# A change to a kernel

A Trainium2 kernel in Tile for eight cores. Each change is traced through the code before it is run; then its result is given, and at the end why.

## The inputs

From the reference program:

~~~python
kernel_name = 'mk_xattn_ffn_d1_seqx_r4_040e11'
~~~

The reference program's inputs, by name, type and shape, before any split over the cores:

~~~text
x: bfloat16 [128, 128, 256]
ctx_1024: bfloat16 [128, 128, 256]
L0_xattn_Wq: bfloat16 [256, 256]
L0_xattn_bq: bfloat16 [256]
L0_xattn_Wk: bfloat16 [256, 256]
L0_xattn_bk: bfloat16 [256]
L0_xattn_Wv: bfloat16 [256, 256]
L0_xattn_bv: bfloat16 [256]
L0_xattn_Wo: bfloat16 [256, 256]
L0_xattn_bo: bfloat16 [256]
L0_ffn_router_w: bfloat16 [32, 256]
L0_ffn_router_b: bfloat16 [32]
L0_ffn_weights1: bfloat16 [32, 256, 64]
L0_ffn_bias1: bfloat16 [32, 64]
L0_ffn_weights2: bfloat16 [32, 64, 256]
L0_ffn_bias2: bfloat16 [32, 256]
~~~

## The kernel

This version passes the check below.

~~~python
import numpy as np
import ml_dtypes
import concourse.bass as bass
import concourse.tile as tile
from concourse import mybir
from concourse.libnrt import PhysicalAddress
from concourse.replica_groups import get_dma_mask_from_physical, logical_to_physical_core_id
BF = mybir.dt.bfloat16
F32 = mybir.dt.float32
I32 = mybir.dt.int32
AF = mybir.ActivationFunctionType
ALU = mybir.AluOpType
AX = mybir.AxisListType
P = 128
T = 16
D = 256
E = 32
G = 4
PHASES = ((0, 12, 128), (12, 16, 64))
XROWS = 8192
ALLC = ("core_a", "core_b", "hbm")
def input_shard_spec():
    return {"x": (ALLC, None, None), "ctx_1024": (ALLC, None, None)}
def _np_bf(a):
    return np.ascontiguousarray(np.asarray(a, dtype=np.float32).astype(ml_dtypes.bfloat16))
def kernel(tc, ins, outs):
    nc = tc.nc
    out = outs[0]
    x, ctx = ins["x"], ins["ctx_1024"]
    ident_d = nc.inline_tensor(_np_bf(np.eye(P)), name="c_ident")
    tri_d = nc.inline_tensor(_np_bf(np.triu(np.ones((P, P)), 1)), name="c_tri")
    par = (np.arange(P) // 16) % 2
    mask_d = nc.inline_tensor(np.stack([par == 0, par == 1], 1).astype(np.float32), name="c_mask")
    sel = np.zeros((P, P), np.float32)
    sel[0] = 1
    sel[64] = 1
    sel_d = nc.inline_tensor(_np_bf(sel), name="c_sel")
    sel64 = np.zeros((P, P), np.float32)
    sel64[0, :64] = 1
    sel64[64, 64:] = 1
    sel64_d = nc.inline_tensor(_np_bf(sel64), name="c_sel64")
    eb = np.stack([np.arange(E) * 128, np.arange(E) * 64])
    ebase_d = nc.inline_tensor(np.tile(eb[None], (P, 1, 1)).astype(np.float32), name="c_ebase")
    with (
        tc.sbuf_pool(name="const", bufs=1) as ap,
        tc.sbuf_pool(name="wk", bufs=2) as wk,
        tc.psum_pool(name="psS", bufs=2) as psS,
        tc.psum_pool(name="psA", bufs=1) as psA,
        tc.psum_pool(name="psM", bufs=3) as psM,
    ):
        xs = [nc.dram_tensor("xs_scratch%d" % k, (XROWS, D), BF) for k in range(2)]
        ys = [nc.dram_tensor("ys_scratch%d" % k, (XROWS, D), BF) for k in range(2)]
        ident = ap.tile([P, P], BF, name="ident")
        tri = ap.tile([P, P], BF, name="tri")
        ones = ap.tile([P, P], BF, name="ones")
        selt = ap.tile([P, P], BF, name="selt")
        selt64 = ap.tile([P, P], BF, name="selt64")
        mask = ap.tile([P, 2], F32, name="mask")
        ebase = ap.tile([P, 2, E], F32, name="ebase")
        w1 = ap.tile([P, E, 2, 64], BF, name="w1")
        w2 = ap.tile([P, 16, D], BF, name="w2")
        b2p = ap.tile([P, 16, D], BF, name="b2p")
        b1t = ap.tile([P, 16], F32, name="b1t")
        b1b = ap.tile([P, 16], BF, name="b1b")
        x2 = ap.tile([P, T, D], BF, name="x2")
        destf = ap.tile([P, T], F32, name="destf")
        desti = ap.tile([P, T], I32, name="desti")
        land = [ap.tile([P, 7, G * D], BF, name="land%d" % g) for g in range(4)]
        x_sb = ap.tile([P, T, D], BF, name="x_sb")
        c_sb = ap.tile([P, T, D], BF, name="c_sb")
        zt = ap.tile([P, 4 * D], BF, name="zt")
        nc.sync.dma_start(ident[:], ident_d[:, :])
        wsb = {}
        for n in ("Wq", "Wk", "Wv", "Wo"):
            wsb[n] = ap.tile([P, 2, D], BF, name="w_" + n)
        def ldw(eng, n):
            eng.dma_start(wsb[n][:], ins["L0_xattn_" + n][:, :].rearrange("(k p) d -> p k d", p=P))
        def ldx(g, n=G):
            s = slice(g * G, g * G + n)
            nc.sync.dma_start(x_sb[:, s, :], x[s, :, :].rearrange("b p d -> p b d"))
        def ldc(g, n=G):
            s = slice(g * G, g * G + n)
            nc.scalar.dma_start(c_sb[:, s, :], ctx[s, :, :].rearrange("b p d -> p b d"))
        ldx(0)
        ldc(0)
        ldw(nc.sync, "Wq")
        ldw(nc.scalar, "Wk")
        ldw(nc.scalar, "Wv")
        rw_sb = ap.tile([E, D], BF, name="rw_sb")
        nc.scalar.dma_start(rw_sb[:], ins["L0_ffn_router_w"][:, :])
        cols = {}
        cbt = ap.tile([P, 4, 2], BF, name="cbt")
        cft = ap.tile([P, 4, 2], F32, name="cft")
        for k, n in enumerate(("bq", "bk", "bv", "bo")):
            nc.gpsimd.dma_start(cbt[:, k, :], ins["L0_xattn_" + n][:].rearrange("(k p) -> p k", p=P))
            cols[n] = cft[:, k, :]
        nc.gpsimd.dma_start(mask[:], mask_d[:, :])
        ldw(nc.sync, "Wo")
        bo_bc = ap.tile([P, D], BF, name="bo_bc")
        nc.sync.dma_start(bo_bc[:], ins["L0_xattn_bo"][:].partition_broadcast(P))
        ldx(1)
        ldc(1)
        ldx(2)
        ldc(2)
        ldx(3)
        ldc(3)
        rb_bc = ap.tile([P, E], BF, name="rb_bc")
        nc.sync.dma_start(rb_bc[:], ins["L0_ffn_router_b"][:].partition_broadcast(P))
        nc.gpsimd.dma_start(tri[:], tri_d[:, :])
        nc.gpsimd.dma_start(ebase[:], ebase_d[:, :, :])
        mh = ap.tile([P, T], F32, name="mh")
        nc.vector.memset(mh[:], -0.5)
        nc.vector.memset(ones[:], 1.0)
        nc.vector.memset(zt[:], 0.0)
        V = ap.tile([P, T, 16, 17], BF, name="V")
        nc.vector.memset(V[:, :, :, 16:17], 1.0)
        nc.gpsimd.memset(b2p[:], 0.0)
        R = ap.tile([P, T + 2, E], BF, name="R")
        nc.vector.memset(R[:], 0.0)
        def late_loads():
            for k, n in ((0, 8), (1, 4)):
                nc.sync.dma_start(
                    xs[k][0 : n * 512, :].rearrange("(q p f) d -> p q (f d)", p=P, f=4),
                    zt[:].unsqueeze(1).to_broadcast([P, n, 4 * D]),
                )
            nc.sync.dma_start(w1[:], ins["L0_ffn_weights1"][:, :, :].rearrange("e (p k) h -> p e k h", k=2))
            for q in range(2):
                nc.sync.dma_start(
                    w2[64 * q : 64 * q + 64, :, :],
                    ins["L0_ffn_weights2"][:, :, :].rearrange("(j q) h d -> q h j d", q=2)[q],
                )
                nc.sync.dma_start(
                    b2p[64 * q : 64 * q + 1, :, :],
                    ins["L0_ffn_bias2"][:, :].rearrange("(j q) d -> q j d", q=2)[q : q + 1],
                )
                nc.sync.dma_start(
                    b1b[64 * q : 64 * q + 64, :],
                    ins["L0_ffn_bias1"][:, :].rearrange("(j q) h -> q h j", q=2)[q],
                )
            nc.sync.dma_start(selt[:], sel_d[:, :])
            nc.sync.dma_start(selt64[:], sel64_d[:, :])
        wqT = ap.tile([P, 2, D], BF, name="wqT")
        wkT = ap.tile([P, 2, D], BF, name="wkT")
        wvT = ap.tile([P, 2, D], BF, name="wvT")
        woR = ap.tile([P, 2, D + E], BF, name="woR")
        rwT = ap.tile([P, 2, 2, E], BF, name="rwT")
        bop = ap.tile([P, D + E], BF, name="bop")
        bof = ap.tile([P, D + E], F32, name="bof")
        sel2 = ap.tile([P, P], BF, name="sel2")
        nc.gpsimd.memset(sel2[:], 0.0)
        nc.gpsimd.memset(sel2[0:1, :], 1.0)
        nc.gpsimd.memset(sel2[32:33, :], 1.0)
        nc.gpsimd.memset(bop[:], 0.0)
        rbf = ap.tile([P, E], F32, name="rbf")
        bqs = ap.tile([P, 2], F32, name="bqs")
        Z = ap.tile([P, T, E], F32, name="Z")
        mv1 = ap.tile([P, T, 2], F32, name="mv1")
        mv2 = ap.tile([P, T, 2], F32, name="mv2")
        rs1 = ap.tile([P, T], F32, name="rs1")
        sd1 = ap.tile([P, T], F32, name="sd1")
        nm1 = ap.tile([P, T], F32, name="nm1")
        rs2 = ap.tile([P, T], F32, name="rs2")
        sd2 = ap.tile([P, T], F32, name="sd2")
        nm2 = ap.tile([P, T], F32, name="nm2")
        M = ap.tile([P, T, E], BF, name="M")
        def mm(shape, dt):
            return psM.tile(shape, dt, name="mm")
        gb = [dict() for _ in range(4)]
        def ln1_stats(t):
            st = wk.tile([P, 6], F32, name="st")
            nc.vector.bn_stats(st[:], x_sb[:, t, :])
            nc.vector.bn_aggr(mv1[:, t, :], st[:])
        def ln1_a(g):
            ts = slice(g * G, g * G + G)
            ve = wk.tile([P, G], F32, name="ve1")
            nc.vector.tensor_scalar(ve[:], mv1[:, ts, 1], 1e-5, None, ALU.add)
            nc.gpsimd.tensor_tensor(rs1[:, ts], ve[:], mh[:, 0:G], ALU.pow)
        def ln1_b(g):
            ts = slice(g * G, g * G + G)
            eng = nc.vector if g < 2 else nc.gpsimd
            gb[g]["xn"] = wk.tile([P, G, D], BF, name="xn")
            for i in range(G):
                t = g * G + i
                eng.tensor_scalar(gb[g]["xn"][:, i, :], x_sb[:, t, :], mv1[:, t, 0:1], rs1[:, t : t + 1], ALU.subtract, ALU.mult)
        def ln1_c(g):
            ts = slice(g * G, g * G + G)
            nc.vector.scalar_tensor_tensor(sd1[:, ts], mv1[:, ts, 1], 1e-5, rs1[:, ts], ALU.add, ALU.mult)
        def tr(g, nm):
            src = gb[g]["xn"][:] if nm == "xnT" else c_sb[:, g * G : g * G + G, :]
            pt = mm([P, 2, G, P], BF)
            for dk in range(2):
                for i in range(G):
                    nc.tensor.transpose(pt[:, dk, i, :], src[:, i, dk * P : dk * P + P], ident[:])
            d = wk.tile([P, 2, G * P], BF, name=nm)
            nc.vector.tensor_copy(d[:], pt[:].rearrange("p k a b -> p k (a b)"))
            gb[g][nm] = d
        def qk(g, p):
            b = gb[g]
            if p == 0:
                b["qT"] = wk.tile([P, 2, 512], BF, name="qT")
                b["kT"] = [wk.tile([P, 2, 512], BF, name="kT%d" % q) for q in range(2)]
            pk = mm([P, 512], F32)
            for dk in range(2):
                nc.tensor.matmul(pk[:], wkT[:, dk, p * P : p * P + P], b["cT"][:, dk, :], start=dk == 0, stop=dk == 1)
            kk = wk.tile([P, 512], BF, name="kk")
            nc.scalar.activation(kk[:], pk[:], AF.Identity, bias=cols["bk"][:, p : p + 1])
            pq = mm([P, 512], F32)
            for dk in range(2):
                nc.tensor.matmul(pq[:], wqT[:, dk, p * P : p * P + P], b["xnT"][:, dk, :], start=dk == 0, stop=dk == 1)
            nc.scalar.activation(b["qT"][:, p, :], pq[:], AF.Identity, bias=bqs[:, p : p + 1])
            for q in range(2):
                nc.vector.tensor_scalar(b["kT"][q][:, p, :], kk[:], mask[:, q : q + 1], None, ALU.mult)
        def vz(g, a0):
            b = gb[g]
            pv = mm([P, 2, D], F32)
            for a in range(2):
                i = a0 * 2 + a
                for dk in range(2):
                    nc.tensor.matmul(pv[:, a, :], b["cT"][:, dk, i * P : i * P + P], wvT[:, dk, :], start=dk == 0, stop=dk == 1)
            t = g * G + a0 * 2
            nc.scalar.copy(V[:, t : t + 2, :, 0:16], pv[:].rearrange("p a (h e) -> p a h e", e=16))
        def zz(g):
            b = gb[g]
            ts = slice(g * G, g * G + G)
            pa = mm([P, G, E], F32)
            for i in range(G):
                for dk in range(2):
                    for hl in range(2):
                        nc.tensor.matmul(pa[:, i, :], b["xnT"][:, dk, i * P : i * P + P], rwT[:, dk, hl, :], start=dk + hl == 0, stop=dk + hl == 2)
            nc.vector.tensor_tensor(Z[:, ts, :], pa[:], sd1[:, ts].unsqueeze(2).to_broadcast([P, G, E]), ALU.mult)
        PTs = {}
        def scores(t, rr):
            g, i = divmod(t, G)
            b = gb[g]
            tk = slice(i * P, i * P + P)
            if rr == 0:
                PTs[t] = wk.tile([P, 4, 512], BF, name="PT", bufs=3)
            ps = psS.tile([P, 2, 512], F32, name="S")
            for pp in range(2):
                for q in range(2):
                    for r2 in range(2):
                        r = rr * 2 + r2
                        nc.tensor.matmul(
                            ps[:, r2, (pp * 2 + q) * P : (pp * 2 + q) * P + P],
                            b["kT"][q][32 * r : 32 * r + 32, pp, tk],
                            b["qT"][32 * r : 32 * r + 32, pp, tk],
                            start=True, stop=True, tile_position=(32 * r, 0),
                        )
            nc.scalar.activation(PTs[t][:, rr * 2 : rr * 2 + 2, :], ps[:], AF.Exp)
        atts = {}
        def avs(t):
            PT = PTs.pop(t)
            av = psA.tile([P, 16, 17], F32, name="av")
            for r in range(4):
                for pp in range(2):
                    for q in range(2):
                        h = 8 * pp + 2 * r + q
                        c0 = (pp * 2 + q) * P
                        nc.tensor.matmul(av[:, h, :], PT[:, r, c0 : c0 + P], V[:, t, h, :], start=True, stop=True)
            rec = wk.tile([P, 16], F32, name="rec")
            nc.vector.reciprocal(rec[:], av[:, :, 16])
            att = wk.tile([P, 16, 16], BF, name="att")
            nc.vector.tensor_tensor(att[:], av[:, :, 0:16], rec[:].unsqueeze(2).to_broadcast([P, 16, 16]), ALU.mult)
            atts[t] = att
        aTs = {}
        def o1(t):
            att = atts.pop(t)
            af = att[:].rearrange("p a b -> p (a b)")
            pt = mm([P, 2, P], BF)
            for dk in range(2):
                nc.tensor.transpose(pt[:, dk, :], af[:, dk * P : dk * P + P], ident[:])
            aT = wk.tile([P, 2, P], BF, name="aT")
            nc.vector.tensor_copy(aT[:], pt[:])
            aTs[t] = aT
        def o2(t):
            aT = aTs.pop(t)
            po = mm([P, D + E], F32)
            nc.tensor.matmul(po[:], sel2[:], bop[:], start=True, stop=False)
            for dk in range(2):
                nc.tensor.matmul(po[:], aT[:, dk, :], woR[:, dk, :], start=False, stop=False)
            nc.tensor.matmul(po[:, 0:D], ident[:], x_sb[:, t, :], start=False, stop=True)
            st2 = wk.tile([P, 6], F32, name="st2")
            nc.vector.bn_stats(st2[:], po[:, 0:D])
            nc.vector.bn_aggr(mv2[:, t, :], st2[:])
            nc.vector.tensor_tensor(Z[:, t, :], po[:, D : D + E], Z[:, t, :], ALU.add)
            nc.scalar.copy(x2[:, t, :], po[:, 0:D])
        def phase_of(g):
            for k, (a, b_, c) in enumerate(PHASES):
                if a <= g * G < b_:
                    return k
        def r1a(g):
            ts = slice(g * G, g * G + G)
            ve = wk.tile([P, G], F32, name="ve2")
            nc.vector.tensor_scalar(ve[:], mv2[:, ts, 1], 1e-5, None, ALU.add)
            nc.gpsimd.tensor_tensor(rs2[:, ts], ve[:], mh[:, 0:G], ALU.pow)
            gb[g]["xn2"] = wk.tile([P, G, D], BF, name="xn2")
            for i in range(G):
                t = g * G + i
                eng = nc.vector if g == 3 and i % 2 else nc.gpsimd
                eng.tensor_scalar(gb[g]["xn2"][:, i, :], x2[:, t, :], mv2[:, t, 0:1], rs2[:, t : t + 1], ALU.subtract, ALU.mult)
        def r1b(g):
            ts = slice(g * G, g * G + G)
            val = wk.tile([P, G, E], F32, name="val")
            nc.vector.tensor_tensor(val[:], Z[:, ts, :], rs2[:, ts].unsqueeze(2).to_broadcast([P, G, E]), ALU.mult)
            nc.vector.tensor_tensor(val[:], val[:], rbf[:].unsqueeze(1).to_broadcast([P, G, E]), ALU.add)
            mx = wk.tile([P, G], F32, name="mx")
            nc.vector.tensor_reduce(mx[:], val[:], AX.X, ALU.max)
            nc.vector.tensor_tensor(M[:, ts, :], val[:], mx[:].unsqueeze(2).to_broadcast([P, G, E]), ALU.is_ge)
        def r2a(g):
            ts = slice(g * G, g * G + G)
            k = phase_of(g)
            first = g * G == PHASES[k][0]
            prk = mm([P, G, E], F32)
            nc.tensor.matmul(prk[:], tri[:], M[:, ts, :], start=True, stop=False)
            for d in range(1, G):
                nc.tensor.matmul(prk[:, d:, :], ones[:], M[:, g * G : g * G + G - d, :], start=False, stop=first and d == G - 1)
            prev = range(PHASES[k][0] // G, g)
            for g0 in prev:
                nc.tensor.matmul(prk[:], ones[:], R[:, g0, :].unsqueeze(1).to_broadcast([P, G, E]), start=False, stop=g0 == prev[-1])
            rk = wk.tile([P, G, E], F32, name="rk")
            nc.vector.tensor_tensor(rk[:], prk[:], ebase[:, k, :].unsqueeze(1).to_broadcast([P, G, E]), ALU.add)
            nc.vector.tensor_tensor(rk[:], rk[:], M[:, ts, :], ALU.mult)
            nc.vector.tensor_reduce(destf[:, ts], rk[:], AX.X, ALU.add)
            nc.vector.tensor_scalar(desti[:, ts], destf[:, ts], 0.0, float(XROWS - 1), ALU.max, ALU.min)
        def r2b(g):
            b = gb[g]
            k = phase_of(g)
            for i in range(G):
                t = g * G + i
                sc = nc.gpsimd.indirect_dma_start(
                    out=xs[k][:, :], out_offset=bass.IndirectOffsetOnAxis(ap=desti[:, t : t + 1], axis=0),
                    in_=b["xn2"][:, i, :], in_offset=None,
                )
                tc.declare_no_dep(sc.ins, group="scat%d" % k, reason="rows are disjoint")
                tc.add_to_no_dep_group("scat%d" % k, sc.ins)
        def r2c(g):
            ts = slice(g * G, g * G + G)
            with nc.allow_low_precision("counts up to 4 are exact"):
                nc.vector.tensor_reduce(R[:, g, :], M[:, ts, :].rearrange("p t e -> p e t"), AX.X, ALU.add)
        mo = {}
        def m_load(k, ch):
            cap = PHASES[k][2]
            base = 0
            rows = slice(base + ch * 512, base + ch * 512 + 512)
            xe = wk.tile([P, 4, D], BF, name="xe", bufs=4)
            nc.sync.dma_start(xe[:], xs[k][rows, :].rearrange("(e s) d -> s e d", s=P))
            mo[k, ch] = [xe, rows]
        def m_tr(k, ch):
            xe = mo[k, ch][0]
            px = mm([P, 4, 2, P], BF)
            xr = xe[:].rearrange("p e (d k) -> p e k d", k=2)
            for e in range(4):
                for kk in range(2):
                    nc.tensor.transpose(px[:, e, kk, :], xr[:, e, kk, :], ident[:])
            xT = wk.tile([P, 4, 2, P], BF, name="xT")
            nc.vector.tensor_copy(xT[:], px[:])
            mo[k, ch][0] = xT
        def m_g1(k, ch):
            xT = mo[k, ch][0]
            if PHASES[k][2] == 128:
                ph = psA.tile([P, 2, P], F32, name="av")
                hs = wk.tile([P, 2, P], BF, name="hs")
                for jj in range(2):
                    for q in range(2):
                        e = 2 * jj + q
                        for kk in range(2):
                            nc.tensor.matmul(
                                ph[64 * q : 64 * q + 64, jj, :], w1[:, ch * 4 + e, kk, :], xT[:, e, kk, :],
                                start=kk == 0, stop=kk == 1, tile_position=(0, 64 * q),
                            )
                for jj in range(2):
                    j = ch * 2 + jj
                    nc.scalar.activation(hs[:, jj, :], ph[:, jj, :], AF.Relu, bias=b1t[:, j : j + 1])
            else:
                ph = psA.tile([P, 4, 64], F32, name="av")
                hs = wk.tile([P, 4, 64], BF, name="hs")
                for jj in range(4):
                    for q in range(2):
                        for kk in range(2):
                            nc.tensor.matmul(
                                ph[64 * q : 64 * q + 64, jj, :], w1[:, ch * 8 + 2 * jj + q, kk, :], xT[:, jj, kk, 64 * q : 64 * q + 64],
                                start=kk == 0, stop=kk == 1, tile_position=(0, 64 * q),
                            )
                for jj in range(4):
                    j = ch * 4 + jj
                    nc.scalar.activation(hs[:, jj, :], ph[:, jj, :], AF.Relu, bias=b1t[:, j : j + 1])
            mo[k, ch][0] = hs
        def m_g2(k, ch):
            hs, rows = mo.pop((k, ch))
            yt = wk.tile([P, 4, D], BF, name="yt")
            if PHASES[k][2] == 128:
                yv = yt[:].rearrange("p (j q) d -> p q j d", q=2)
                pyt = psS.tile([P, 2, 512], F32, name="S")
                pys = [pyt[:, q, :].rearrange("p (a d) -> p a d", d=D) for q in range(2)]
                for jj in range(2):
                    j = ch * 2 + jj
                    for st_ in range(2):
                        for q in range(2):
                            rs = slice(64 * q, 64 * q + 64)
                            lh = hs[rs, jj, :] if st_ == 0 else selt[rs, :]
                            rh = w2 if st_ == 0 else b2p
                            nc.tensor.matmul(pys[q][:, jj, :], lh, rh[rs, j, :], start=st_ == 0, stop=st_ == 1, tile_position=(64 * q, 0))
                nc.scalar.activation(yv[:, 0], pys[0], AF.Relu)
                nc.vector.tensor_scalar(yv[:, 1], pys[1], 0.0, None, ALU.max)
            else:
                pyt = psS.tile([P, 2, 512], F32, name="S")
                for hf in range(2):
                    py = pyt[:, hf, :].rearrange("p (a d) -> p a d", d=D)
                    for jj in range(2):
                        j = ch * 4 + hf * 2 + jj
                        for st_ in range(2):
                            for q in range(2):
                                rs = slice(64 * q, 64 * q + 64)
                                lh = hs[rs, hf * 2 + jj, :] if st_ == 0 else selt64[rs, rs]
                                rh = w2 if st_ == 0 else b2p
                                nc.tensor.matmul(py[rs, jj, :], lh, rh[rs, j, :], start=st_ == 0, stop=st_ == 1, tile_position=(64 * q, 64 * q))
                    if hf == 0:
                        nc.scalar.activation(yt[:, 0:2, :], py, AF.Relu)
                    else:
                        nc.vector.tensor_scalar(yt[:, 2:4, :], py, 0.0, None, ALU.max)
            nc.scalar.dma_start(ys[k][rows, :].rearrange("(e s) d -> s e d", s=P), yt[:])
        def gather(t):
            yg = wk.tile([P, D], BF, name="yg", bufs=4)
            nc.gpsimd.indirect_dma_start(
                out=yg[:], out_offset=None, in_=ys[phase_of(t // G)][:, :],
                in_offset=bass.IndirectOffsetOnAxis(ap=desti[:, t : t + 1], axis=0),
            )
            nc.vector.tensor_tensor(x2[:, t, :], yg[:], x2[:, t, :], ALU.add)
        def store0(g):
            nc.scalar.dma_start(
                out[g * G : g * G + G, :, :].rearrange("b p d -> p b d"), x2[:, g * G : g * G + G, :]
            )
        with tc.collective(replica_groups=[list(range(8))], shared_outs=[l[:] for l in land], sems=4) as cc:
            def send(g):
                for arm in tc.SwitchCoreId([mybir.EngineType.Pool, mybir.EngineType.SP], n=128):
                    r = arm.logical % 8
                    if r == 0:
                        if g == 0:
                            cc.wait_entry_barrier(synchronizes=[l[:] for l in land])
                        nc.sync.dma_start(
                            out[g * G : g * G + G, :, :].rearrange("b p d -> p b d"), x2[:, g * G : g * G + G, :]
                        )
                        cc.wait_inc(cc.sems[g], _expected(arm), acquire=[land[g][:]])
                        for rr in range(1, 8):
                            nc.sync.dma_start(
                                out[rr * T + g * G : rr * T + g * G + G, :, :].rearrange("b p d -> p b d"),
                                land[g][:, rr - 1, :].rearrange("p (b d) -> p b d", d=D),
                            )
                    else:
                        pa, mk = _target(arm)
                        cc.remote_dma(
                            land[g][:, r - 1, :], x2[:, g * G : g * G + G, :].rearrange("p b d -> p (b d)"),
                            remote_sem=cc.sems[g], pid=pa.pnc, routing_id=pa.rid, dma_engine_mask=mk,
                        )
            ctx_m = tc.manual_schedule()
            ctx_m.__enter__()
            for i in range(G):
                ln1_stats(i)
            ln1_a(0)
            def wtr(n, dst, sc):
                pt = mm([P, 2, D], BF)
                for dk in range(2):
                    for ok in range(2):
                        nc.tensor.transpose(pt[:, dk, ok * P : ok * P + P], wsb[n][:, ok, dk * P : dk * P + P], ident[:])
                nc.vector.tensor_scalar(dst, pt[:], sc, None, ALU.mult)
            tr(0, "cT")
            wtr("Wk", wkT[:], 1.0)
            ln1_b(0)
            wtr("Wq", wqT[:], 0.25)
            nc.vector.tensor_copy(cft[:], cbt[:])
            nc.vector.tensor_scalar(bqs[:], cols["bq"], 0.25, None, ALU.mult)
            tr(0, "xnT")
            qk(0, 0)
            qk(0, 1)
            wtr("Wv", wvT[:], 1.0)
            for i in range(G):
                ln1_stats(G + i)
            ln1_a(1)
            vz(0, 0)
            vz(0, 1)
            def prep_o():
                wtr("Wo", woR[:, :, 0:D], 1.0)
                rsum = ap.tile([E, 1], F32, name="rsum")
                nc.vector.tensor_reduce(rsum[:], rw_sb[:], AX.X, ALU.add)
                nc.vector.tensor_scalar(rsum[:], rsum[:], 1.0 / D, None, ALU.mult)
                rwc = ap.tile([E, D], F32, name="rwc")
                nc.vector.tensor_scalar(rwc[:], rw_sb[:], rsum[:], None, ALU.subtract)
                rwh = ap.tile([E, 2, D], BF, name="rwh")
                nc.vector.tensor_copy(rwh[:, 0, :], rwc[:])
                nc.vector.tensor_tensor(rwh[:, 1, :], rwc[:], rwh[:, 0, :], ALU.subtract)
                pt = mm([P, 2, 2, E], BF)
                for dk in range(2):
                    for hl in range(2):
                        nc.tensor.transpose(pt[:, dk, hl, :], rwh[:, hl, dk * P : dk * P + P], ident[0:E, 0:E])
                nc.vector.tensor_copy(rwT[:], pt[:])
                nc.vector.tensor_copy(rbf[:], rb_bc[:])
            def prep_o2():
                pm = mm([P, 2, E], F32)
                for dk in range(2):
                    for ok in range(2):
                        for hl in range(2):
                            nc.tensor.matmul(pm[:, dk, :], wsb["Wo"][:, ok, dk * P : dk * P + P], rwT[:, ok, hl, :], start=ok + hl == 0, stop=ok + hl == 2)
                nc.vector.tensor_copy(woR[:, :, D : D + E], pm[:])
                bvb = ap.tile([P, 2, P], BF, name="bvb")
                bob = ap.tile([P, 2, P], BF, name="bob")
                for k in range(2):
                    nc.vector.tensor_scalar(bvb[:, k, :], ones[:], cols["bv"][:, k : k + 1], None, ALU.mult)
                    nc.vector.tensor_scalar(bob[:, k, :], ones[:], cols["bo"][:, k : k + 1], None, ALU.mult)
                pb = mm([P, D + E], F32)
                for k in range(2):
                    nc.tensor.matmul(pb[:, 0:D], bvb[:, k, :], woR[:, k, 0:D], start=k == 0, stop=k == 1)
                for k in range(2):
                    nc.tensor.matmul(pb[:, D : D + E], bvb[:, k, :], woR[:, k, D : D + E], start=k == 0, stop=False)
                for k in range(2):
                    for hl in range(2):
                        nc.tensor.matmul(pb[:, D : D + E], bob[:, k, :], rwT[:, k, hl, :], start=False, stop=k + hl == 2)
                nc.vector.tensor_tensor(bof[:, 0:D], pb[:, 0:D], bo_bc[:], ALU.add)
                nc.vector.tensor_copy(bof[:, D : D + E], pb[:, D : D + E])
                nc.vector.tensor_copy(bop[0:1, :], bof[0:1, :])
                bl = ap.tile([P, D + E], BF, name="bl")
                nc.vector.tensor_copy(bl[32:33, :], bof[32:33, :])
                nc.vector.tensor_tensor(bop[32:33, :], bof[32:33, :], bl[32:33, :], ALU.subtract)
            F = {t: [] for t in range(T + 16)}
            F[0] += [lambda: ln1_c(0), lambda: ln1_b(1), prep_o]
            F[1] += [prep_o2, lambda: zz(0), late_loads]
            for g in range(3):
                n = g + 1
                F[g * G + 0] += [lambda n=n: ln1_c(n), lambda n=n: tr(n, "cT"), lambda n=n: tr(n, "xnT")]
                F[g * G + 1] += [lambda n=n: qk(n, 0)]
                F[g * G + 2] += [lambda n=n: qk(n, 1)]
                F[g * G + 3] += [lambda n=n: vz(n, 0), lambda n=n: vz(n, 1)]
                F[n * G + 1] += [lambda n=n: zz(n)]
                if g < 2:
                    for i in range(2):
                        F[g * G + i] += [lambda n=n, i=i: ln1_stats((n + 1) * G + 2 * i), lambda n=n, i=i: ln1_stats((n + 1) * G + 2 * i + 1)]
                    F[g * G + 1] += [lambda n=n: ln1_a(n + 1)]
                    F[g * G + 2] += [lambda n=n: ln1_b(n + 1)]
            for g in range(4):
                b = g * G + 6
                F[b] += [lambda g=g: r1a(g)]
                F[b + 1] += [lambda g=g: r1b(g)]
                F[b + 2] += [lambda g=g: r2a(g), lambda g=g: r2b(g), lambda g=g: r2c(g)]
            moeq = []
            def queue_moe(k):
                nch = E * PHASES[k][2] // 512
                for ch in range(nch + 3):
                    for dlt, f in ((3, m_g2), (2, m_g1), (1, m_tr), (0, m_load)):
                        c = ch - dlt
                        if 0 <= c < nch:
                            moeq.append(lambda f=f, k=k, c=c: f(k, c))
            nc.vector.tensor_copy(b1t[:], b1b[:]) if False else None
            for t in range(T + 6):
                if t < T:
                    scores(t, 0)
                if 1 <= t <= T:
                    avs(t - 1)
                if t < T:
                    scores(t, 1)
                if 3 <= t <= T + 2:
                    o2(t - 3)
                if 2 <= t <= T + 1:
                    o1(t - 2)
                for f in F[t]:
                    f()
                if t == 8:
                    nc.vector.tensor_copy(b1t[:], b1b[:])
                if t == T + 2:
                    queue_moe(0)
                    queue_moe(1)
                if t >= T + 2:
                    for _ in range(3):
                        moeq.pop(0)()
            while moeq:
                moeq.pop(0)()
            ctx_m.__exit__(None, None, None)
            for g in range(4):
                for i in range(G):
                    gather(g * G + i)
                send(g)
def _phys(arm, rank):
    base = arm.logical - arm.logical % 8
    return logical_to_physical_core_id(base + rank, arm.node_id_4, trn_type="TRN2")
def _target(arm):
    ph = _phys(arm, 0)
    return PhysicalAddress.from_phys(ph, node_id=arm.node_id_4), get_dma_mask_from_physical(arm.pa.phys, ph)
def _expected(arm):
    me = arm.pa.phys
    return sum(bin(get_dma_mask_from_physical(_phys(arm, rr), me)).count("1") for rr in range(1, 8))
~~~

## The check

Each version is built for the chip and then run in the instruction-level simulator with its race detector on. The run must end, and the outputs must be finite and agree with the reference within bounds. A version can fail by a data race, a semaphore race, a deadlock, NaN or inf, wrong values, a read of memory that it has not written, or a refusal by the build. The simulator fills memory that was never written with NaN and refuses most reads of bytes that still belong to an earlier tile. Tile gives a tile its slot at its first write; tiles of one tag take their slots in the order in which the code first writes them, while other ready work may be reordered; a deadlock over slots is found when the kernel is built.

## Change 1, to the kernel above

~~~diff
--- before.py
+++ after.py
@@ -1,3 +1,4 @@
+import contextlib
 import numpy as np
 import ml_dtypes
 import concourse.bass as bass
@@ -44,10 +45,11 @@
     with (
         tc.sbuf_pool(name="const", bufs=1) as ap,
         tc.sbuf_pool(name="wk", bufs=2) as wk,
-        tc.psum_pool(name="psS", bufs=2) as psS,
-        tc.psum_pool(name="psA", bufs=1) as psA,
-        tc.psum_pool(name="psM", bufs=3) as psM,
+        contextlib.ExitStack() as px_,
     ):
+        psS = px_.enter_context(tc.psum_pool(name="psS", bufs=2))
+        psA = px_.enter_context(tc.psum_pool(name="psA", bufs=1))
+        psM = px_.enter_context(tc.psum_pool(name="psM", bufs=3))
         xs = [nc.dram_tensor("xs_scratch%d" % k, (XROWS, D), BF) for k in range(2)]
         ys = [nc.dram_tensor("ys_scratch%d" % k, (XROWS, D), BF) for k in range(2)]
         ident = ap.tile([P, P], BF, name="ident")
@@ -191,10 +193,10 @@
             for dk in range(2):
                 for i in range(G):
                     nc.tensor.transpose(pt[:, dk, i, :], src[:, i, dk * P : dk * P + P], ident[:])
-            d = wk.tile([P, 2, G * P], BF, name=nm)
+            d = wk.tile([P, 2, G * P], BF, name=nm, bufs=3 if nm == "xnT" else 2)
             nc.vector.tensor_copy(d[:], pt[:].rearrange("p k a b -> p k (a b)"))
             gb[g][nm] = d
-        def qk(g, p):
+        def qk_mm(g, p):
             b = gb[g]
             if p == 0:
                 b["qT"] = wk.tile([P, 2, 512], BF, name="qT")
@@ -202,32 +204,31 @@
             pk = mm([P, 512], F32)
             for dk in range(2):
                 nc.tensor.matmul(pk[:], wkT[:, dk, p * P : p * P + P], b["cT"][:, dk, :], start=dk == 0, stop=dk == 1)
-            kk = wk.tile([P, 512], BF, name="kk")
-            nc.scalar.activation(kk[:], pk[:], AF.Identity, bias=cols["bk"][:, p : p + 1])
             pq = mm([P, 512], F32)
             for dk in range(2):
                 nc.tensor.matmul(pq[:], wqT[:, dk, p * P : p * P + P], b["xnT"][:, dk, :], start=dk == 0, stop=dk == 1)
-            nc.scalar.activation(b["qT"][:, p, :], pq[:], AF.Identity, bias=bqs[:, p : p + 1])
+            b["pk"], b["pq"] = pk, pq
+        def qk_act(g, p):
+            b = gb[g]
+            kk = wk.tile([P, 512], BF, name="kk")
+            nc.scalar.activation(kk[:], b["pk"][:], AF.Identity, bias=cols["bk"][:, p : p + 1])
+            nc.scalar.activation(b["qT"][:, p, :], b["pq"][:], AF.Identity, bias=bqs[:, p : p + 1])
+            b["kk"] = kk
+        def qk_dve(g, p):
+            b = gb[g]
             for q in range(2):
-                nc.vector.tensor_scalar(b["kT"][q][:, p, :], kk[:], mask[:, q : q + 1], None, ALU.mult)
-        def vz(g, a0):
+                nc.vector.tensor_scalar(b["kT"][q][:, p, :], b["kk"][:], mask[:, q : q + 1], None, ALU.mult)
+        def vz_mm(g, a0):
             b = gb[g]
             pv = mm([P, 2, D], F32)
             for a in range(2):
                 i = a0 * 2 + a
                 for dk in range(2):
                     nc.tensor.matmul(pv[:, a, :], b["cT"][:, dk, i * P : i * P + P], wvT[:, dk, :], start=dk == 0, stop=dk == 1)
+            b["pv%d" % a0] = pv
+        def vz_act(g, a0):
             t = g * G + a0 * 2
-            nc.scalar.copy(V[:, t : t + 2, :, 0:16], pv[:].rearrange("p a (h e) -> p a h e", e=16))
-        def zz(g):
-            b = gb[g]
-            ts = slice(g * G, g * G + G)
-            pa = mm([P, G, E], F32)
-            for i in range(G):
-                for dk in range(2):
-                    for hl in range(2):
-                        nc.tensor.matmul(pa[:, i, :], b["xnT"][:, dk, i * P : i * P + P], rwT[:, dk, hl, :], start=dk + hl == 0, stop=dk + hl == 2)
-            nc.vector.tensor_tensor(Z[:, ts, :], pa[:], sd1[:, ts].unsqueeze(2).to_broadcast([P, G, E]), ALU.mult)
+            nc.scalar.copy(V[:, t : t + 2, :, 0:16], gb[g]["pv%d" % a0][:].rearrange("p a (h e) -> p a h e", e=16))
         PTs = {}
         def scores(t, rr):
             g, i = divmod(t, G)
@@ -248,42 +249,60 @@
                         )
             nc.scalar.activation(PTs[t][:, rr * 2 : rr * 2 + 2, :], ps[:], AF.Exp)
         atts = {}
-        def avs(t):
+        avt = {}
+        def av_mm(t):
             PT = PTs.pop(t)
-            av = psA.tile([P, 16, 17], F32, name="av")
+            av = avt[t][0]
             for r in range(4):
                 for pp in range(2):
                     for q in range(2):
                         h = 8 * pp + 2 * r + q
                         c0 = (pp * 2 + q) * P
                         nc.tensor.matmul(av[:, h, :], PT[:, r, c0 : c0 + P], V[:, t, h, :], start=True, stop=True)
+        def av_dve(t):
+            av = avt[t][0]
             rec = wk.tile([P, 16], F32, name="rec")
             nc.vector.reciprocal(rec[:], av[:, :, 16])
             att = wk.tile([P, 16, 16], BF, name="att")
             nc.vector.tensor_tensor(att[:], av[:, :, 0:16], rec[:].unsqueeze(2).to_broadcast([P, 16, 16]), ALU.mult)
             atts[t] = att
         aTs = {}
-        def o1(t):
-            att = atts.pop(t)
-            af = att[:].rearrange("p a b -> p (a b)")
-            pt = mm([P, 2, P], BF)
+        def o1_mm(t, pt):
+            af = atts.pop(t)[:].rearrange("p a b -> p (a b)")
             for dk in range(2):
                 nc.tensor.transpose(pt[:, dk, :], af[:, dk * P : dk * P + P], ident[:])
+        def o1_dve(t, pt):
             aT = wk.tile([P, 2, P], BF, name="aT")
-            nc.vector.tensor_copy(aT[:], pt[:])
+            nc.vector.tensor_copy(aT[:], pt)
             aTs[t] = aT
-        def o2(t):
+        def a_tile(ta, to):
+            bank = psA.tile([P, 512], F32, name="av")
+            if ta is not None:
+                avt[ta] = (bank[:, 0:272].rearrange("p (h e) -> p h e", e=17),)
+            return bank[:, 384:512].bitcast(BF).rearrange("p (k c) -> p k c", c=P)
+        pos = {}
+        def o2_mm(t):
             aT = aTs.pop(t)
-            po = mm([P, D + E], F32)
-            nc.tensor.matmul(po[:], sel2[:], bop[:], start=True, stop=False)
+            g, i = divmod(t, G)
+            po = mm([P, 512], F32)
+            nc.tensor.matmul(po[:, 0 : D + E], sel2[:], bop[:], start=True, stop=False)
             for dk in range(2):
-                nc.tensor.matmul(po[:], aT[:, dk, :], woR[:, dk, :], start=False, stop=False)
+                nc.tensor.matmul(po[:, 0 : D + E], aT[:, dk, :], woR[:, dk, :], start=False, stop=False)
             nc.tensor.matmul(po[:, 0:D], ident[:], x_sb[:, t, :], start=False, stop=True)
+            for dk in range(2):
+                for hl in range(2):
+                    nc.tensor.matmul(po[:, 288:320], gb[g]["xnT"][:, dk, i * P : i * P + P], rwT[:, dk, hl, :], start=dk + hl == 0, stop=dk + hl == 2)
+            pos[t] = po
+        def o2_act(t):
+            nc.scalar.copy(x2[:, t, :], pos[t][:, 0:D])
+        def o2_dve(t):
+            po = pos.pop(t)
+            zt_ = wk.tile([P, E], F32, name="zt_")
+            nc.vector.tensor_copy(zt_[:], po[:, D : D + E])
+            nc.vector.scalar_tensor_tensor(Z[:, t, :], po[:, 288:320], sd1[:, t : t + 1], zt_[:], ALU.mult, ALU.add)
             st2 = wk.tile([P, 6], F32, name="st2")
-            nc.vector.bn_stats(st2[:], po[:, 0:D])
+            nc.vector.bn_stats(st2[:], x2[:, t, :])
             nc.vector.bn_aggr(mv2[:, t, :], st2[:])
-            nc.vector.tensor_tensor(Z[:, t, :], po[:, D : D + E], Z[:, t, :], ALU.add)
-            nc.scalar.copy(x2[:, t, :], po[:, 0:D])
         def phase_of(g):
             for k, (a, b_, c) in enumerate(PHASES):
                 if a <= g * G < b_:
@@ -310,15 +329,21 @@
             ts = slice(g * G, g * G + G)
             k = phase_of(g)
             first = g * G == PHASES[k][0]
-            prk = mm([P, G, E], F32)
-            nc.tensor.matmul(prk[:], tri[:], M[:, ts, :], start=True, stop=False)
+            prt = mm([P, 512], F32)
+            prk = prt[:, 0 : G * E].rearrange("p (a b) -> p a b", b=E)
+            nc.tensor.matmul(prk, tri[:], M[:, ts, :], start=True, stop=False)
             for d in range(1, G):
                 nc.tensor.matmul(prk[:, d:, :], ones[:], M[:, g * G : g * G + G - d, :], start=False, stop=first and d == G - 1)
             prev = range(PHASES[k][0] // G, g)
             for g0 in prev:
-                nc.tensor.matmul(prk[:], ones[:], R[:, g0, :].unsqueeze(1).to_broadcast([P, G, E]), start=False, stop=g0 == prev[-1])
+                nc.tensor.matmul(prk, ones[:], R[:, g0, :].unsqueeze(1).to_broadcast([P, G, E]), start=False, stop=g0 == prev[-1])
+            gb[g]["prk"] = prk
+        def r2d(g):
+            ts = slice(g * G, g * G + G)
+            k = phase_of(g)
+            prk = gb[g]["prk"]
             rk = wk.tile([P, G, E], F32, name="rk")
-            nc.vector.tensor_tensor(rk[:], prk[:], ebase[:, k, :].unsqueeze(1).to_broadcast([P, G, E]), ALU.add)
+            nc.vector.tensor_tensor(rk[:], prk, ebase[:, k, :].unsqueeze(1).to_broadcast([P, G, E]), ALU.add)
             nc.vector.tensor_tensor(rk[:], rk[:], M[:, ts, :], ALU.mult)
             nc.vector.tensor_reduce(destf[:, ts], rk[:], AX.X, ALU.add)
             nc.vector.tensor_scalar(desti[:, ts], destf[:, ts], 0.0, float(XROWS - 1), ALU.max, ALU.min)
@@ -347,7 +372,7 @@
             mo[k, ch] = [xe, rows]
         def m_tr(k, ch):
             xe = mo[k, ch][0]
-            px = mm([P, 4, 2, P], BF)
+            px = psX.tile([P, 4, 2, P], BF, name="px")
             xr = xe[:].rearrange("p e (d k) -> p e k d", k=2)
             for e in range(4):
                 for kk in range(2):
@@ -358,8 +383,8 @@
         def m_g1(k, ch):
             xT = mo[k, ch][0]
             if PHASES[k][2] == 128:
-                ph = psA.tile([P, 2, P], F32, name="av")
-                hs = wk.tile([P, 2, P], BF, name="hs")
+                ph = psH.tile([P, 2, P], F32, name="ph")
+                hs = wk.tile([P, 2, P], BF, name="hs", bufs=3)
                 for jj in range(2):
                     for q in range(2):
                         e = 2 * jj + q
@@ -372,8 +397,8 @@
                     j = ch * 2 + jj
                     nc.scalar.activation(hs[:, jj, :], ph[:, jj, :], AF.Relu, bias=b1t[:, j : j + 1])
             else:
-                ph = psA.tile([P, 4, 64], F32, name="av")
-                hs = wk.tile([P, 4, 64], BF, name="hs")
+                ph = psH.tile([P, 4, 64], F32, name="ph")
+                hs = wk.tile([P, 4, 64], BF, name="hs64", bufs=3)
                 for jj in range(4):
                     for q in range(2):
                         for kk in range(2):
@@ -387,11 +412,9 @@
             mo[k, ch][0] = hs
         def m_g2(k, ch):
             hs, rows = mo.pop((k, ch))
-            yt = wk.tile([P, 4, D], BF, name="yt")
+            yt = [wk.tile([P, 2, D], BF, name="yt%d" % q) for q in range(2)]
+            py = [psY.tile([P, 2, D], F32, name="py") for _ in range(2)]
             if PHASES[k][2] == 128:
-                yv = yt[:].rearrange("p (j q) d -> p q j d", q=2)
-                pyt = psS.tile([P, 2, 512], F32, name="S")
-                pys = [pyt[:, q, :].rearrange("p (a d) -> p a d", d=D) for q in range(2)]
                 for jj in range(2):
                     j = ch * 2 + jj
                     for st_ in range(2):
@@ -399,13 +422,9 @@
                             rs = slice(64 * q, 64 * q + 64)
                             lh = hs[rs, jj, :] if st_ == 0 else selt[rs, :]
                             rh = w2 if st_ == 0 else b2p
-                            nc.tensor.matmul(pys[q][:, jj, :], lh, rh[rs, j, :], start=st_ == 0, stop=st_ == 1, tile_position=(64 * q, 0))
-                nc.scalar.activation(yv[:, 0], pys[0], AF.Relu)
-                nc.vector.tensor_scalar(yv[:, 1], pys[1], 0.0, None, ALU.max)
+                            nc.tensor.matmul(py[q][:, jj, :], lh, rh[rs, j, :], start=st_ == 0, stop=st_ == 1, tile_position=(64 * q, 0))
             else:
-                pyt = psS.tile([P, 2, 512], F32, name="S")
                 for hf in range(2):
-                    py = pyt[:, hf, :].rearrange("p (a d) -> p a d", d=D)
                     for jj in range(2):
                         j = ch * 4 + hf * 2 + jj
                         for st_ in range(2):
@@ -413,12 +432,13 @@
                                 rs = slice(64 * q, 64 * q + 64)
                                 lh = hs[rs, hf * 2 + jj, :] if st_ == 0 else selt64[rs, rs]
                                 rh = w2 if st_ == 0 else b2p
-                                nc.tensor.matmul(py[rs, jj, :], lh, rh[rs, j, :], start=st_ == 0, stop=st_ == 1, tile_position=(64 * q, 64 * q))
-                    if hf == 0:
-                        nc.scalar.activation(yt[:, 0:2, :], py, AF.Relu)
-                    else:
-                        nc.vector.tensor_scalar(yt[:, 2:4, :], py, 0.0, None, ALU.max)
-            nc.scalar.dma_start(ys[k][rows, :].rearrange("(e s) d -> s e d", s=P), yt[:])
+                                nc.tensor.matmul(py[hf][rs, jj, :], lh, rh[rs, j, :], start=st_ == 0, stop=st_ == 1, tile_position=(64 * q, 64 * q))
+            nc.scalar.activation(yt[0][:], py[0][:], AF.Relu)
+            nc.vector.tensor_scalar(yt[1][:], py[1][:], 0.0, None, ALU.max)
+            yd = ys[k][rows, :].rearrange("(e s) d -> s e d", s=P)
+            for q in range(2):
+                sl = slice(q, 4, 2) if PHASES[k][2] == 128 else slice(2 * q, 2 * q + 2)
+                (nc.scalar if q == 0 else nc.sync).dma_start(yd[:, sl, :], yt[q][:])
         def gather(t):
             yg = wk.tile([P, D], BF, name="yg", bufs=4)
             nc.gpsimd.indirect_dma_start(
@@ -470,14 +490,16 @@
             nc.vector.tensor_copy(cft[:], cbt[:])
             nc.vector.tensor_scalar(bqs[:], cols["bq"], 0.25, None, ALU.mult)
             tr(0, "xnT")
-            qk(0, 0)
-            qk(0, 1)
+            qk_mm(0, 0)
+            qk_act(0, 0)
+            qk_dve(0, 0)
+            qk_mm(0, 1)
+            qk_act(0, 1)
+            qk_dve(0, 1)
             wtr("Wv", wvT[:], 1.0)
             for i in range(G):
                 ln1_stats(G + i)
             ln1_a(1)
-            vz(0, 0)
-            vz(0, 1)
             def prep_o():
                 wtr("Wo", woR[:, :, 0:D], 1.0)
                 rsum = ap.tile([E, 1], F32, name="rsum")
@@ -520,58 +542,93 @@
                 bl = ap.tile([P, D + E], BF, name="bl")
                 nc.vector.tensor_copy(bl[32:33, :], bof[32:33, :])
                 nc.vector.tensor_tensor(bop[32:33, :], bof[32:33, :], bl[32:33, :], ALU.subtract)
-            F = {t: [] for t in range(T + 16)}
-            F[0] += [lambda: ln1_c(0), lambda: ln1_b(1), prep_o]
-            F[1] += [prep_o2, lambda: zz(0), late_loads]
+            NS = T + 16
+            FP = {t: [] for t in range(-1, NS)}
+            FA = {t: [] for t in range(-1, NS)}
+            FD = {t: [] for t in range(-1, NS)}
+            FQ = {t: [] for t in range(-1, NS)}
+            FP[0] += [lambda: vz_mm(0, 0), lambda: vz_mm(0, 1)]
+            vz_first = True
+            FD[0] += [lambda: ln1_b(1), lambda: ln1_c(0)]
             for g in range(3):
                 n = g + 1
-                F[g * G + 0] += [lambda n=n: ln1_c(n), lambda n=n: tr(n, "cT"), lambda n=n: tr(n, "xnT")]
-                F[g * G + 1] += [lambda n=n: qk(n, 0)]
-                F[g * G + 2] += [lambda n=n: qk(n, 1)]
-                F[g * G + 3] += [lambda n=n: vz(n, 0), lambda n=n: vz(n, 1)]
-                F[n * G + 1] += [lambda n=n: zz(n)]
-                if g < 2:
-                    for i in range(2):
-                        F[g * G + i] += [lambda n=n, i=i: ln1_stats((n + 1) * G + 2 * i), lambda n=n, i=i: ln1_stats((n + 1) * G + 2 * i + 1)]
-                    F[g * G + 1] += [lambda n=n: ln1_a(n + 1)]
-                    F[g * G + 2] += [lambda n=n: ln1_b(n + 1)]
+                s0 = g * G
+                FP[s0 + 0 + (g == 0)] += [lambda n=n: tr(n, "cT"), lambda n=n: tr(n, "xnT")]
+                FP[s0 + 1 + (g == 0)] += [lambda n=n: qk_mm(n, 0)]
+                FA[s0 + 2 + (g == 0)] += [lambda n=n: qk_act(n, 0)]
+                FD[s0 + 2 + (g == 0)] += [lambda n=n: qk_dve(n, 0)]
+                FP[s0 + 2 + (g == 0)] += [lambda n=n: qk_mm(n, 1)]
+                FA[s0 + 3 + (g == 0)] += [lambda n=n: qk_act(n, 1)]
+                FD[s0 + 3 + (g == 0)] += [lambda n=n: qk_dve(n, 1)]
+                FP[s0 + 3 + (g == 0)] += [lambda n=n: vz_mm(n, 0), lambda n=n: vz_mm(n, 1)]
+                FA[s0 + 4 + (g == 0)] += [lambda n=n: vz_act(n, 0), lambda n=n: vz_act(n, 1)]
+                FD[s0 + 1] += [lambda n=n: ln1_c(n)]
+            for i in range(4):
+                FD[i // 2].append(lambda i=i: ln1_stats(8 + i))
+                FD[2 + i].append(lambda i=i: ln1_stats(12 + i))
+            FD[1].append(lambda: ln1_a(2))
+            FQ[2].append(lambda: ln1_b(2))
+            FD[5].append(lambda: ln1_a(3))
+            FQ[6].append(lambda: ln1_b(3))
+            FP[0].append(prep_o)
+            FP[1].insert(0, prep_o2)
+            FD[1].append(late_loads)
+            FD[8].append(lambda: nc.vector.tensor_copy(b1t[:], b1b[:]))
+            for t in range(T):
+                FD[t + 4].append(lambda t=t: o2_dve(t))
             for g in range(4):
-                b = g * G + 6
-                F[b] += [lambda g=g: r1a(g)]
-                F[b + 1] += [lambda g=g: r1b(g)]
-                F[b + 2] += [lambda g=g: r2a(g), lambda g=g: r2b(g), lambda g=g: r2c(g)]
-            moeq = []
-            def queue_moe(k):
-                nch = E * PHASES[k][2] // 512
-                for ch in range(nch + 3):
-                    for dlt, f in ((3, m_g2), (2, m_g1), (1, m_tr), (0, m_load)):
-                        c = ch - dlt
-                        if 0 <= c < nch:
-                            moeq.append(lambda f=f, k=k, c=c: f(k, c))
-            nc.vector.tensor_copy(b1t[:], b1b[:]) if False else None
+                b = g * G + 7
+                FD[b].append(lambda g=g: r1a(g))
+                FD[b + 1].append(lambda g=g: r1b(g))
+                FP[b + 1].append(lambda g=g: r2a(g))
+                FD[b + 2] += [lambda g=g: r2d(g), lambda g=g: r2c(g)]
+                FQ[b + 2].append(lambda g=g: r2b(g))
             for t in range(T + 6):
                 if t < T:
                     scores(t, 0)
-                if 1 <= t <= T:
-                    avs(t - 1)
+                for f in FA[t]:
+                    f()
+                if t == 1:
+                    vz_act(0, 0)
+                    vz_act(0, 1)
+                ta = t - 1 if 1 <= t <= T else None
+                to = t - 2 if 2 <= t <= T + 1 else None
+                if ta is not None or to is not None:
+                    pt = a_tile(ta, to)
+                if ta is not None:
+                    av_mm(ta)
+                if to is not None:
+                    o1_mm(to, pt)
                 if t < T:
                     scores(t, 1)
+                if ta is not None:
+                    av_dve(ta)
+                if to is not None:
+                    o1_dve(to, pt)
                 if 3 <= t <= T + 2:
-                    o2(t - 3)
-                if 2 <= t <= T + 1:
-                    o1(t - 2)
-                for f in F[t]:
+                    o2_mm(t - 3)
+                    o2_act(t - 3)
+                for f in FP[t]:
                     f()
-                if t == 8:
-                    nc.vector.tensor_copy(b1t[:], b1b[:])
-                if t == T + 2:
-                    queue_moe(0)
-                    queue_moe(1)
-                if t >= T + 2:
-                    for _ in range(3):
-                        moeq.pop(0)()
-            while moeq:
-                moeq.pop(0)()
+                for f in FD[t]:
+                    f()
+                for f in FQ[t]:
+                    f()
+            px_.close()
+            psX = px_.enter_context(tc.psum_pool(name="psX", bufs=2))
+            psH = px_.enter_context(tc.psum_pool(name="psH", bufs=2))
+            psY = px_.enter_context(tc.psum_pool(name="psY", bufs=4))
+            seq = [(0, c) for c in range(8)] + [(1, c) for c in range(4)]
+            n = len(seq)
+            for c in range(n + 4):
+                if c < n:
+                    m_load(*seq[c])
+                if 1 <= c <= n:
+                    m_tr(*seq[c - 1])
+                if 2 <= c <= n + 1:
+                    m_g1(*seq[c - 2])
+                if 4 <= c <= n + 3:
+                    m_g2(*seq[c - 4])
             ctx_m.__exit__(None, None, None)
             for g in range(4):
                 for i in range(G):
~~~

### Trace

1. Hunks in order.
- PSUM pools move into `px_`: psS 2x2 banks, psA 1, psM 3, 8 in all.
- `xnT` gets 3 slots.
- `qk` splits into `qk_mm`, `qk_act`, `qk_dve`; `vz` into `vz_mm`, `vz_act`; `zz` is removed.
- `avs`/`o1` share one `av` bank: columns 0:272 fp32, and 384:512 viewed as bf16.
- `o2` becomes `o2_mm`, `o2_act`, `o2_dve`, with router columns 288:320.
- `r2a` splits off `r2d`.
- The MoE stages move to psX, psH, psY, with two `yt` tiles and two stores.
- The step tables FP, FA, FD, FQ replace F, and the MoE loop runs after `px_.close()`.

2. Pools. `px_.close()` leaves psM, psA, psS in reverse order, and the stack is then entered again. psX 2 + psH 2 + psY 4 = 8 banks. `px` is 4*2*128*2 = 2048 bytes and `py` is 2*256*4 = 2048, one bank each. The nested functions read `psX`, `psH`, `psY` only after they are assigned. This fits.

3. Shared `av` bank. Does a `first_mm` in the transposes destroy a running sum? Each `av_mm` matmul is `start=True, stop=True`, so nothing accumulates there. By the Trainium skill's PSUM page, `first_mm` clears bits and not data. 128 fp32 columns hold 256 bf16, which is `[k=2, c=128]`, with even runs on word boundaries. No loss.

4. `po` bank. The group on 0:288 is finished in PE order before the matmul on 288:320 starts with `dk + hl == 0`. That start clears bits of a sum that takes no more addends. 320 columns lie inside 512. `scalar_tensor_tensor` reads one PSUM tensor and SBUF `zt_`, within the limit of one PSUM tensor input. Legal.

5. LayerNorm sources. Stats 8..11 run in FD[0] and FD[1], `ln1_a(2)` is appended after them in FD[1], and `ln1_b(2)` is in FQ[2]. Stats 12..15 run in FD[2]..FD[5], with `ln1_a(3)` last in FD[5] and `ln1_b(3)` in FQ[6]. `ln1_c(0..3)` stand at 0, 1, 5, 9, before `o2_dve` at 4, 8, 12, 16. `xnT` of group 0 is last read by `o2_mm(3)` at step 6, and the fourth `xnT` comes at FP[8]. Three slots suffice.

6. Are the score operands of group 1 complete when `scores(4, 0)` runs? For g=0, n=1, s0=0:
- `FP[s0 + 2 + (g == 0)]` puts `qk_mm(1,1)` in FP[3].
- `FA[s0 + 3 + (g == 0)]` puts `qk_act(1,1)` in FA[4].
- FD[4] holds `qk_dve(1,1)`.

At t=4 the loop first runs `scores(t, 0)` and only then `for f in FA[t]`. `scores(4,0)` loops `pp in range(2)` and reads `b["kT"][q][..., pp, tk]` and `b["qT"][..., pp, tk]`. Plane 1 of both has no writer yet. Group 1's `qT` and `kT` sit in the second of two slots, never used before. The read precedes the write in program order, so dependency tracking makes the write wait for the read. For g=1 the same call is in FA[7], ahead of step 8, and for g=2 in FA[11]; only group 1 is hit. On any schedule that gets this far, NaN bytes are read.

7. Slots of `mm`, three in psM, now held across steps. Step 0: `vz_mm(0,0)` and `vz_mm(0,1)` take two, freed by `vz_act` at step 1. `prep_o` takes its two tiles in turn from the third, each freed by a DVE copy that needs nothing later. No block.

8. Step 1: `vz_act` frees two. `pm`, `pb` and two `tr` tiles each drain at once on DVE. Step 2: `qk_mm(1,0)` holds pk, pq. Step 3: FA[3] frees them, `o2_mm(0)` takes po0, and `qk_mm(1,1)` takes pk, pq. Three are held.

9. Step 4. FA[4] `qk_act(1,1)` frees pk, pq, leaving po0. `o2_mm(1)` takes po1. po0 is still held, since `FD[t + 4].append(lambda t=t: o2_dve(t))` puts its last reader in FD[4]. FP[4] in order is `vz_mm(1,0)`, `vz_mm(1,1)` (s0=0, +3+1), then `tr(2,"cT")`, `tr(2,"xnT")` (s0=4, +0). `vz_mm(1,0)` takes the third slot; `vz_mm(1,1)` is a fourth live tile.

10. Which reader can free a slot for `vz_mm(1,1)` in the written order?
- po0 needs `o2_dve(0)` in FD[4]. On VectorE it stands after `tr(2,"cT")`'s `tensor_copy`, which FP[4] emits. That copy needs transposes which stand on TensorE after `vz_mm(1,1)`.
- po1 needs `o2_dve(1)` in FD[5], later still.
- pv of `vz_mm(1,0)` needs `vz_act(1,0)` in FA[5], behind the Exp of `scores(5,0)` on ScalarE, whose matmuls are also later on TensorE.

All three releases depend on work behind the blocked matmul. The cycle closes.

11. Could reordering escape it? `o2_dve(0)` has its data and could be moved ahead of the transposes' copy. The whole region is inside `tc.manual_schedule()`, whose body is not printed, and its name points to the written order. Under that order the cycle is found at build, before any simulated read. If VectorE work may move up, the build may survive, and step 6 then fails in simulation.

12. A middle case for contrast. Step 7 holds po3, po4, pv(2,0) and wants pv(2,1). `o2_dve(3)` in FD[7] follows only `qk_dve(2,1)`, whose source FA[7] is done. There the wait resolves; step 4 differs because the g=0 shift puts `vz_mm` and `tr` in the same FP list.

13. MoE, briefly. `m_g2` trails `m_g1` by two steps, so `hs` with 3 slots suffices. `sl` is `q, q+2` for phase 0 and halves for phase 1, matching which expert each `py` holds. Nothing is found.

14. Weighing. The unwritten plane-1 read is certain once the kernel runs. The slot cycle at step 4 follows from the written engine order and is met earlier, at build. The forecast is a deadlock over `mm` slots, with the read of unwritten `qT`/`kT` as the next failure if work is reordered.

Verdict before the run: it deadlocks (chance of passing: 3 in 100).

### Result

The version deadlocked.

~~~text
concourse.bass_interp.DeadlockException: Deadlock detected!
Tile mm_682 (needed by I-683, InstMatmult from kernel.py::227) is waiting for a slot of tag 'mm' (without tag= or offset=, a tile's tag is its name) of pool 'psM' (bufs=3); all of that tag's slots are held by mm_597, mm_667, mm_677.
If the tiles on a line above must be live at the same time, raise bufs= for their tag or give some of them another tag.
Core 0, ins I-684, InstMatmult from kernel.py::227 deadlocked waiting for instruction I-683, InstMatmult from kernel.py::227 to start in instruction I-684
Core 0, ins I-685, InstMatmult from kernel.py::227 deadlocked waiting for instruction I-684, InstMatmult from kernel.py::227 to start in instruction I-685
Core 0, ins I-688, InstMatmult from kernel.py::195 deadlocked waiting for instruction I-683, InstMatmult from kernel.py::227 to start in instruction I-688
Core 0, ins I-688, InstMatmult from kernel.py::195 deadlocked waiting for instruction I-686, InstMatmult from kernel.py::227 to start in instruction I-688
Core 0, ins I-689, InstMatmult from kernel.py::195 deadlocked waiting for instruction I-688, InstMatmult from kernel.py::195 to start in instruction I-689
Core 0, ins I-690, InstMatmult from kernel.py::195 deadlocked waiting for instruction I-688, InstMatmult from kernels/tile_own_f
~~~

## Trying a fix

Steps 9 and 10 found it: mm_682, line 227, is `vz_mm(1,1)`'s tile; holders mm_597, mm_667, mm_677 are likely po0, po1 and `vz_mm(1,0)`'s; line 195 is `tr`. The repair also covers step 6 and moves `r1b` before the `r2a` that reads `M`.

~~~diff
--- before.py
+++ after.py
@@ -555,12 +555,12 @@
                 s0 = g * G
                 FP[s0 + 0 + (g == 0)] += [lambda n=n: tr(n, "cT"), lambda n=n: tr(n, "xnT")]
-                FP[s0 + 1 + (g == 0)] += [lambda n=n: qk_mm(n, 0)]
-                FA[s0 + 2 + (g == 0)] += [lambda n=n: qk_act(n, 0)]
-                FD[s0 + 2 + (g == 0)] += [lambda n=n: qk_dve(n, 0)]
-                FP[s0 + 2 + (g == 0)] += [lambda n=n: qk_mm(n, 1)]
-                FA[s0 + 3 + (g == 0)] += [lambda n=n: qk_act(n, 1)]
-                FD[s0 + 3 + (g == 0)] += [lambda n=n: qk_dve(n, 1)]
-                FP[s0 + 3 + (g == 0)] += [lambda n=n: vz_mm(n, 0), lambda n=n: vz_mm(n, 1)]
-                FA[s0 + 4 + (g == 0)] += [lambda n=n: vz_act(n, 0), lambda n=n: vz_act(n, 1)]
+                FP[s0 + 1] += [lambda n=n: qk_mm(n, 0)]
+                FA[s0 + 2] += [lambda n=n: qk_act(n, 0)]
+                FD[s0 + 2] += [lambda n=n: qk_dve(n, 0)]
+                FP[s0 + 2] += [lambda n=n: qk_mm(n, 1)]
+                FA[s0 + 3] += [lambda n=n: qk_act(n, 1)]
+                FD[s0 + 3] += [lambda n=n: qk_dve(n, 1)]
+                FP[s0 + 3] += [lambda n=n: vz_mm(n, 0), lambda n=n: vz_mm(n, 1)]
+                FA[s0 + 4] += [lambda n=n: vz_act(n, 0), lambda n=n: vz_act(n, 1)]
                 FD[s0 + 1] += [lambda n=n: ln1_c(n)]
             for i in range(4):
@@ -576,11 +576,12 @@
             FD[8].append(lambda: nc.vector.tensor_copy(b1t[:], b1b[:]))
             for t in range(T):
-                FD[t + 4].append(lambda t=t: o2_dve(t))
+                FA[t + 4].append(lambda t=t: o2_dve(t))
             for g in range(4):
                 b = g * G + 7
                 FD[b].append(lambda g=g: r1a(g))
-                FD[b + 1].append(lambda g=g: r1b(g))
+                FA[b + 1].append(lambda g=g: r1b(g))
                 FP[b + 1].append(lambda g=g: r2a(g))
-                FD[b + 2] += [lambda g=g: r2d(g), lambda g=g: r2c(g)]
+                FA[b + 2].append(lambda g=g: r2d(g))
+                FD[b + 2].append(lambda g=g: r2c(g))
                 FQ[b + 2].append(lambda g=g: r2b(g))
             for t in range(T + 6):
~~~

Group 1's planes are written by step 3, and every `mm` tile's last reader now precedes, in written order, the write that needs its slot; at most three are live, as in steps 3, 5 to 7 and 9 to 11. `tr` stays at step 1, after `ln1_b(1)`. `r1b` runs at step 8 ahead of `r2a`. The remaining risk is the unrun reopening of the PSUM pools and the router's numbers, judged moderate. Chance of passing: 82 in 100.

The patched version passed the check.

The pass confirms the patch as a whole; it was run in the simulator, not on a chip. No hunk was run alone, so the mends of step 6 and of `r1b` rest on the code. The patch cures the fault for the check and keeps the split stages. On VectorE, `o2_dve`, `r1b` and `r2d` now stand before `av_dve` of their step, an order that the change had left the other way round. `r1b` could also stand in `FD[b]`, after `r1a`.

## Why change 1 failed

The rule, printed in the message, is that a tile waits until a slot of its tag is free; so some release must not depend, through its data or its engine's order, on anything queued behind the waiting matmul. In the kernel at the top, `vz` copies each `pv` out at once and `o2` reads `po` out in the same call, so no `mm` tile is held into a later step.

The second rule is program order: a read written before its producer does not wait for it. `scores(4,0)` stood before the writers of plane 1, and `r2a(g)` in `FP[b + 1]` stood before `r1b(g)` in `FD[b + 1]`, which writes `M`. At the top, `qk(1, 1)` ends before step 4, and `r1b` runs a step before `r2a`.

On a chip. The build stops while the instructions are being ordered, so no program exists and nothing reaches a chip.

The trace in hindsight. The forecast was right. Steps 9 and 10 decided it: "`vz_mm(1,1)` is a fourth live tile", and the release of `po0` stands behind a copy that needs later transposes. One detail of step 5 is false and bears on nothing: `ln1_a(3)` is not last in `FD[5]`, since `o2_dve(1)` is appended after it. The trace also missed a further fault, which no run showed: `r2a(g)` reads `M` before `r1b(g)` writes it. The patched version has `r1b` in `FA[b + 1]`, ahead of `r2a`. Step 11 left open whether VectorE work might move up inside `tc.manual_schedule()`, whose body is not printed; the result settles that the version did not escape. Step 6's fault was not reached by a run either. The patched version lacks it: `qk_act(1,1)` is in `FA[3]` and `qk_dve(1,1)` in `FD[3]`.

To carry over. When a change splits a PSUM tile's matmuls from its evacuation and shifts them between step lists, count the tag's live tiles at each step, and check that some release depends, neither through its data nor through its engine's order, on nothing queued behind the waiting matmul. Then check, list by list, that each producer is still written before its reader.
